# A change to a kernel

A Trainium2 kernel in Tile for eight cores. Each change is traced through the code before it is run; then its result is given, and at the end why.

## The inputs

From the reference program:

~~~python
kernel_name = 'mk_early_fusion_d1_tok_img512_r4_6033d2'
~~~

The reference program's inputs, by name, type and shape, before any split over the cores:

~~~text
x: bfloat16 [64, 3, 224, 224]
txt: bfloat16 [64, 128, 128]
L0_tok_W: bfloat16 [128, 2352]
L0_tok_b: bfloat16 [128]
L0_tok_class_token: bfloat16 [1, 128]
L0_tok_pos_embed: bfloat16 [65, 128]
L0_attn_W_qkv: bfloat16 [128, 256]
L0_attn_gn_qkv_scale: bfloat16 [256]
L0_attn_gn_qkv_bias: bfloat16 [256]
L0_attn_rel_emb: bfloat16 [32, 511]
L0_attn_gn_out_scale: bfloat16 [128]
L0_attn_gn_out_bias: bfloat16 [128]
L0_ffn_Wg: bfloat16 [128, 8]
L0_ffn_W1: bfloat16 [8, 128, 512]
L0_ffn_b1: bfloat16 [8, 512]
L0_ffn_W2: bfloat16 [8, 512, 128]
L0_ffn_b2: bfloat16 [8, 128]
~~~

## The kernel

This version passes the check below.

~~~python
import numpy as np
import ml_dtypes
from concourse import mybir, bass
AF = mybir.ActivationFunctionType
ALU = mybir.AluOpType
AX = mybir.AxisListType
F32 = mybir.dt.float32
I32 = mybir.dt.int32
BF = mybir.dt.bfloat16
L = 193
NT = 25
LI = 200
TK = 97
def input_shard_spec():
    A = ("core_a", "core_b", "hbm")
    return {"x": (A, None, None, None), "txt": (A, None, None)}
def _consts():
    p = np.arange(128)[:, None]
    n = np.arange(128)[None, :]
    ident = (p == n).astype(np.float32)
    cmat = ident - 1.0 / 128
    onesm = np.full((128, 128), 1.0 / 128, np.float32)
    maskq = (np.arange(16)[None, :] == p // 8).astype(np.float32)
    maskz = ((p % 8) == (n % 8)).astype(np.float32)
    fold = np.zeros((128, 2, 32), np.float32)
    onesp = np.zeros((128, 2, 32), np.float32)
    for hh in range(2):
        onesp[:, hh, hh * 16:hh * 16 + 16] = 1.0
        fold[np.arange(128), hh, hh * 16 + np.arange(128) // 8] = 1.0
    msub = ident.copy()
    msub[0, :] = -1.0
    msub[:, 0] = 0.0
    cb = np.concatenate([ident, cmat, onesm, maskq, maskz, fold.reshape(128, 64),
                         onesp.reshape(128, 64), msub], axis=1)
    g8 = (p // 8 == n // 8) / 8.0
    g4 = (p // 4 == n // 4) / 4.0
    h = (n % 64) // 8
    d = n % 8
    selq = (p == h * 16 + 8 + d).astype(np.float32)
    selk = (p == h * 16 + d).astype(np.float32)
    cf = np.concatenate([g8, g4, selq, selk], axis=1).astype(np.float32)
    return cb.astype(ml_dtypes.bfloat16), cf
def kernel(tc, ins, outs):
    nc = tc.nc
    out = outs[0]
    V, S, G, T = nc.vector, nc.scalar, nc.gpsimd, nc.tensor
    cb_np, cf_np = _consts()
    cb_d = nc.inline_tensor(cb_np, name="cbf16")
    hot_np = np.zeros((8, 8, 128), np.float32)
    hot_np[np.arange(8), np.arange(8), 0] = 1.0
    hot_d = nc.inline_tensor(hot_np.astype(ml_dtypes.bfloat16), name="hotrow")
    cf_d = nc.inline_tensor(cf_np, name="cf32")
    with tc.sbuf_pool(name="cst", bufs=1) as cst, \
         tc.sbuf_pool(name="wk", bufs=1) as wk, \
         tc.tile_pool(name="dr", bufs=1, space=bass.MemoryType.DRAM) as dr, \
         tc.psum_pool(name="pa", bufs=3) as pa, \
         tc.psum_pool(name="ph", bufs=2) as ph, \
         tc.psum_pool(name="po", bufs=1) as po:
        def atile(shape, dt=F32):
            return pa.tile(shape, dt, name="a", tag="a")
        def htile(shape, dt=F32):
            return ph.tile(shape, dt, name="h", tag="h")
        su_cm = tc.sbuf_pool(name="su", bufs=1)
        su = su_cm.__enter__()
        Wn = su.tile([128, 2352], BF, name="Wn")
        xt = [su.tile([84, 2, 8, 224], BF, name=f"xt{p}") for p in range(4)]
        txt = su.tile([128, 8, 128], BF, name="txt")
        cb = cst.tile([128, cb_np.shape[1]], BF, name="cb")
        cf = cst.tile([128, 512], F32, name="cf")
        wn = cst.tile([128, 8, 32], BF, name="wn")
        pos = cst.tile([65, 128], BF, name="pos")
        pr = cst.tile([16, 128], BF, name="pr")
        RX = cst.tile([128, 217], BF, name="RX")
        RV0 = cst.tile([128, 16, LI], BF, name="RV0")
        RV1 = cst.tile([65, 16, LI], BF, name="RV1")
        W1 = su.tile([128, 8, 512], BF, name="W1")
        W2 = cst.tile([128, 32, 128], BF, name="W2")
        b1 = su.tile([8, 512], BF, name="b1")
        hot = su.tile([8, 8, 128], BF, name="hot")
        wg = cst.tile([128, 8], BF, name="wg")
        rel = ins["L0_attn_rel_emb"]
        nc.sync.dma_start(out=Wn[:], in_=ins["L0_tok_W"][:, :])
        def load_x(p, eng):
            for b in range(2):
                for c in range(3):
                    eng.dma_start(out=xt[p][28 * c:28 * c + 28, b],
                                  in_=ins["x"][2 * p + b, c].rearrange("(y i) w -> i y w", i=28))
        S.dma_start(out=cb[:], in_=cb_d[:, :])
        load_x(0, nc.sync)
        S.dma_start(out=pos[:], in_=ins["L0_tok_pos_embed"][:, :])
        S.dma_start(out=txt[:, 0:2], in_=ins["txt"][0:2].rearrange("b t c -> t b c"))
        S.dma_start(out=wn[:], in_=ins["L0_attn_W_qkv"][:].rearrange("c (h t) -> c h t", h=8))
        S.dma_start(out=cf[:], in_=cf_d[:, :])
        G.dma_start(out=pr[0:1, :], in_=ins["L0_tok_class_token"][:, :])
        G.dma_start(out=pr[1:2, :], in_=ins["L0_tok_b"][:].unsqueeze(0))
        for r, nm in ((2, "L0_attn_gn_qkv_scale"), (4, "L0_attn_gn_qkv_bias")):
            v = ins[nm][:].rearrange("(o h t) -> o h t", o=1, h=8)
            dst = pr[r:r + 1, :].rearrange("o (h t) -> o h t", h=8)
            G.dma_start(out=dst[:, :, 0:8], in_=v[:, :, 8:16])
            G.dma_start(out=dst[:, :, 8:16], in_=v[:, :, 0:8])
            G.dma_start(out=pr[r + 1:r + 2, :].rearrange("o (h t) -> o h t", h=8), in_=v[:, :, 16:32])
        G.dma_start(out=pr[6:7, :], in_=ins["L0_attn_gn_out_scale"][:].unsqueeze(0))
        G.dma_start(out=pr[7:8, :], in_=ins["L0_attn_gn_out_bias"][:].unsqueeze(0))
        G.dma_start(out=pr[8:16, :], in_=ins["L0_ffn_b2"][:, :])
        for s in range(8):
            S.dma_start(out=RX[16 * s:16 * s + 16, :],
                        in_=bass.AP(tensor=rel, offset=25 * s, ap=[[511, 16], [1, 217]]))
        load_x(1, nc.sync)
        nc.sync.dma_start(out=txt[:, 2:8], in_=ins["txt"][2:8].rearrange("b t c -> t b c"))
        load_x(2, nc.sync)
        nc.sync.dma_start(out=RV0[:], in_=bass.AP(tensor=rel, offset=16 * 511, ap=[[1, 128], [511, 16], [1, LI]]))
        nc.sync.dma_start(out=RV1[:], in_=bass.AP(tensor=rel, offset=16 * 511 + 128, ap=[[1, 65], [511, 16], [1, LI]]))
        load_x(3, nc.sync)
        nc.sync.dma_start(out=W1[:], in_=ins["L0_ffn_W1"][:].rearrange("e d f -> d e f"))
        nc.sync.dma_start(out=b1[:], in_=ins["L0_ffn_b1"][:, :])
        nc.sync.dma_start(out=hot[:], in_=hot_d[:, :, :])
        nc.sync.dma_start(out=W2[:], in_=ins["L0_ffn_W2"][:].rearrange("e (k f) d -> f (e k) d", f=128))
        nc.sync.dma_start(out=wg[:], in_=ins["L0_ffn_Wg"][:, :])
        o = 0
        ident = cb[:, o:o + 128]; o += 128
        cmat = cb[:, o:o + 128]; o += 128
        onesm = cb[:, o:o + 128]; o += 128
        maskq = cb[:, o:o + 16]; o += 16
        maskz = cb[:, o:o + 128]; o += 128
        fold = cb[:, o:o + 64].rearrange("p (k m) -> p k m", k=2); o += 64
        onesp = cb[:, o:o + 64].rearrange("p (k m) -> p k m", k=2); o += 64
        msub = cb[:, o:o + 128]; o += 128
        g8, g4, selq, selk = (cf[:, 128 * k:128 * k + 128] for k in range(4))
        eps5 = cst.tile([128, 1], F32, name="eps5")
        eps4 = cst.tile([128, 1], F32, name="eps4")
        G.memset(eps5[:], 1e-5)
        G.memset(eps4[:], 1e-4)
        hT = [cst.tile([128, 2, 194], BF, name=f"hT{p}") for p in range(4)]
        LREL = [cst.tile([128, 16, LI], BF, name=f"LREL{k}") for k in range(2)]
        LQK = [cst.tile([128, 16, LI], BF, name=f"LQK{p}") for p in range(2)]
        QQ = [cst.tile([128, L], BF, name=f"QQ{p}") for p in range(4)]
        KR = [cst.tile([128, L], BF, name=f"KR{p}") for p in range(4)]
        VP0 = [cst.tile([128, 2, 8, 32], BF, name=f"VP0{p}") for p in range(4)]
        VP1 = [cst.tile([65, 2, 8, 32], BF, name=f"VP1{p}") for p in range(4)]
        for k in range(2):
            V.memset(LREL[k][:].rearrange("p a b -> p (a b)").bitcast(F32), 0.0)
        for p in range(4):
            G.memset(VP0[p][:], 0.0)
            G.memset(VP1[p][:], 0.0)
            if p < 2:
                G.memset(LQK[p][:, :, L:LI], 0.0)
            G.memset(hT[p][:, :, L:194], 0.0)
        maskqf = cst.tile([128, 16, L], BF, name="maskqf")
        G.tensor_copy(maskqf[:], maskq.unsqueeze(2).to_broadcast([128, 16, L]))
        wA = cst.tile([128, 8, 16], BF, name="wA")
        wV = cst.tile([128, 8, 16], BF, name="wV")
        wQ = cst.tile([128, 8, 8], BF, name="wQ")
        wK = cst.tile([128, 8, 8], BF, name="wK")
        G.tensor_copy(wA[:, :, 0:8], wn[:, :, 8:16])
        G.tensor_copy(wA[:, :, 8:16], wn[:, :, 0:8])
        G.tensor_copy(wV[:], wn[:, :, 16:32])
        G.tensor_copy(wQ[:], wn[:, :, 0:8])
        G.tensor_copy(wK[:], wn[:, :, 8:16])
        scr = [dr.tile([2, 128, L], BF, name=f"scr{p}") for p in range(4)]
        PT = cst.tile([128, 16], F32, name="PT")
        posT = cst.tile([128, 65], F32, name="posT")
        ps = atile([128, 1024], BF)
        T.transpose(ps[:, 0:16], pr[:], ident[0:16, 0:16])
        T.transpose(ps[:, 16:81], pos[:], ident[0:65, 0:65])
        V.tensor_copy(PT[:], ps[:, 0:16])
        V.tensor_copy(posT[:], ps[:, 16:81])
        gos, gob = PT[:, 6:7], PT[:, 7:8]
        b2c = cst.tile([128, 1], F32, name="b2c")
        V.tensor_reduce(out=b2c[:], in_=PT[:, 8:16], axis=AX.X, op=ALU.add)
        V.tensor_scalar(out=b2c[:], in0=b2c[:], scalar1=2.0, scalar2=None, op0=ALU.mult)
        WT = su.tile([84, 28, 128], BF, name="WT")
        Wv = Wn[:].rearrange("h (q j) -> h q j", j=28)
        for k in range(2):
            wp = htile([128, 2, 1024], BF)
            for j in range(14):
                T.transpose(wp[0:84, j // 7, 128 * (j % 7):128 * (j % 7) + 128], Wv[:, :, 14 * k + j], ident)
            for q in range(2):
                eng = V.tensor_copy if q == 0 else S.copy
                eng(WT[:, 14 * k + 7 * q:14 * k + 7 * q + 7, :],
                    wp[0:84, q, 0:896].rearrange("p (j h) -> p j h", j=7))
        def prep(p):
            h = hT[p]
            tp = atile([128, 1024], BF)
            for b in range(2):
                T.transpose(tp[:, 128 * b:128 * b + 128], txt[:, 2 * p + b, :], ident)
            S.copy(h[:, :, 65:L], tp[:, 0:256].rearrange("p (b t) -> p b t", b=2))
            pt = atile([128, 2, 64])
            xv = xt[p][:].rearrange("q b y (w j) -> q (b y) w j", j=28)
            for j in range(28):
                T.matmul(pt[:].rearrange("h b (y w) -> h (b y) w", w=8), lhsT=WT[:, j, :], rhs=xv[:, :, :, j],
                         start=(j == 0), stop=(j == 27))
            V.scalar_tensor_tensor(out=h[:, :, 1:65], in0=pt[:], scalar=PT[:, 1:2],
                                   in1=posT[:, 1:65].unsqueeze(1).to_broadcast([128, 2, 64]),
                                   op0=ALU.add, op1=ALU.mult)
            V.tensor_tensor(out=h[:, :, 0:1], in0=PT[:, 0:1].unsqueeze(1).to_broadcast([128, 2, 1]),
                            in1=posT[:, 0:1].unsqueeze(1).to_broadcast([128, 2, 1]), op=ALU.mult)
            yield
            hc = atile([128, 2, L])
            T.matmul(hc[:], lhsT=cmat, rhs=h[:, :, 0:L], start=True, stop=True)
            sq = su.tile([128, 2, L], BF, name="sq", tag="sq", bufs=1)
            S.activation(sq[:], hc[:], AF.Square)
            va = atile([128, 2, L])
            T.matmul(va[:], lhsT=onesm, rhs=sq[:], start=True, stop=True)
            rs = su.tile([128, 2, L], F32, name="rs", tag="rs", bufs=1)
            S.activation(rs[:], va[:], AF.Ln, bias=eps5[:])
            S.activation(rs[:], rs[:], AF.Exp, scale=-0.5)
            xl = su.tile([128, 2, L], BF, name="xl", tag="xl", bufs=2)
            V.tensor_tensor(out=xl[:], in0=hc[:], in1=rs[:], op=ALU.mult)
            yield
            av = htile([128, 2, 512])
            T.matmul(av[:, 0, 0:386].rearrange("p (b t) -> p b t", b=2), lhsT=wA[:].rearrange("c h e -> c (h e)"), rhs=xl[:], start=True, stop=True)
            T.matmul(av[:, 1, 0:386].rearrange("p (b t) -> p b t", b=2), lhsT=wV[:].rearrange("c h e -> c (h e)"), rhs=xl[:, :, ::-1], start=True, stop=True)
            qk = atile([128, 2, L])
            for b in range(2):
                T.matmul(qk[64 * b:64 * b + 64, 0], lhsT=wQ[:].rearrange("c h e -> c (h e)"), rhs=xl[:, b, :], start=True, stop=True)
            for b in range(2):
                T.matmul(qk[64 * b:64 * b + 64, 1], lhsT=wK[:].rearrange("c h e -> c (h e)"), rhs=xl[:, b, ::-1], start=True, stop=True)
            st = wk.tile([128, 4, 6], F32, name="st", tag="st", bufs=2)
            mv = wk.tile([128, 4, 3], F32, name="mv", tag="mv", bufs=2)
            for k in range(4):
                V.bn_stats(out=st[:, k], in_=av[:, k // 2, L * (k % 2):L * (k % 2) + L])
            for k in range(4):
                V.bn_aggr(out=mv[:, k, 0:2], in_=st[:, k])
            V.tensor_tensor(out=mv[:, :, 2], in0=mv[:, :, 0], in1=mv[:, :, 0], op=ALU.mult)
            gp = atile([128, 64])
            T.matmul(gp[:, 0:12], lhsT=g8, rhs=mv[:].rearrange("p a b -> p (a b)"), start=True, stop=True)
            gs = wk.tile([128, 4, 3], F32, name="gs", tag="gs", bufs=2)
            V.tensor_copy(gs[:].rearrange("p a b -> p (a b)"), gp[:, 0:12])
            vg = wk.tile([128, 4], F32, name="vg", tag="vg", bufs=2)
            m2 = wk.tile([128, 4], F32, name="m2", tag="m2", bufs=2)
            V.tensor_tensor(out=m2[:], in0=gs[:, :, 0], in1=gs[:, :, 0], op=ALU.mult)
            V.tensor_tensor(out=vg[:], in0=gs[:, :, 1], in1=gs[:, :, 2], op=ALU.add)
            V.tensor_tensor(out=vg[:], in0=vg[:], in1=m2[:], op=ALU.subtract)
            S.activation(vg[:], vg[:], AF.Ln, bias=eps4[:])
            S.activation(vg[:], vg[:], AF.Exp, scale=-0.5)
            ac = wk.tile([128, 4, 2], F32, name="ac", tag="ac", bufs=2)
            V.tensor_tensor(out=ac[:, :, 0].rearrange("p (k b) -> p k b", k=2), in0=vg[:].rearrange("p (k b) -> p k b", k=2),
                            in1=PT[:, 2:4].unsqueeze(2).to_broadcast([128, 2, 2]), op=ALU.mult)
            V.tensor_tensor(out=m2[:], in0=gs[:, :, 0], in1=ac[:, :, 0], op=ALU.mult)
            V.tensor_tensor(out=ac[:, :, 1].rearrange("p (k b) -> p k b", k=2),
                            in0=PT[:, 4:6].unsqueeze(2).to_broadcast([128, 2, 2]),
                            in1=m2[:].rearrange("p (k b) -> p k b", k=2), op=ALU.subtract)
            gq = atile([128, 64])
            T.matmul(gq[:, 0:4], lhsT=selq, rhs=ac[:, 0:2].rearrange("p a b -> p (a b)"), start=True, stop=True)
            T.matmul(gq[:, 4:8], lhsT=selk, rhs=ac[:, 0:2].rearrange("p a b -> p (a b)"), start=True, stop=True)
            aq = wk.tile([128, 2, 2], F32, name="aq", tag="aq", bufs=2)
            gqv = gq[:, 0:8].rearrange("p (q b c) -> p q b c", q=2, b=2)
            V.tensor_copy(aq[0:64], gqv[0:64, :, 0])
            V.tensor_copy(aq[64:128], gqv[64:128, :, 1])
            yield
            qn = su.tile([128, 2, L], BF, name="qn", tag="qn", bufs=2)
            for b in range(2):
                V.tensor_scalar(out=qn[:, b], in0=av[:, 0, L * b:L * b + L], scalar1=ac[:, b, 0:1], scalar2=ac[:, b, 1:2],
                                op0=ALU.mult, op1=ALU.add)
            nc.sync.dma_start(out=scr[p][:].rearrange("b c t -> c b t"), in_=qn[:])
            S.activation(QQ[p][:], qk[:, 0], AF.Identity, bias=aq[:, 0, 1:2], scale=aq[:, 0, 0:1])
            V.tensor_scalar(out=KR[p][:], in0=qk[:, 1], scalar1=aq[:, 1, 0:1], scalar2=aq[:, 1, 1:2], op0=ALU.mult, op1=ALU.add)
            vn = su.tile([128, 2, L], BF, name="vn", tag="vn", bufs=2)
            for b in range(2):
                S.activation(vn[:, b], av[:, 1, L * b:L * b + L], AF.Identity, bias=ac[:, 2 + b, 1:2], scale=ac[:, 2 + b, 0:1])
            vp = atile([128, 4, 128], BF)
            for b in range(2):
                T.transpose(vp[:, b], vn[:, b, 0:128], ident)
                T.transpose(vp[0:65, 2 + b], vn[:, b, 128:L], ident)
            for b in range(2):
                for (dst, src) in ((VP0[p], vp[:, b]), (VP1[p], vp[0:65, 2 + b])):
                    for hh in range(2):
                        V.tensor_copy(dst[:, b].rearrange("p (g k) m -> p g k m", k=2)[:, :, hh, 16 * hh:16 * hh + 16],
                                      src.rearrange("p (g k d) -> p g k d", k=2, d=16)[:, :, hh])
            yield
        def fill(p):
            for s in range(8):
                ni = min(25, L - 25 * s)
                nc.sync.dma_start(out=LREL[p % 2][16 * s:16 * s + 16, :, 25 * s:25 * s + ni],
                                  in_=scr[p][:, :, 25 * s:25 * s + ni].rearrange("b (h e) t -> e (b h) t", e=16))
            V.tensor_tensor(out=LQK[p % 2][:, :, 0:L], in0=QQ[p][:].unsqueeze(1).to_broadcast([128, 16, L]), in1=maskqf[:], op=ALU.mult)
        def attn_logits(p, LS):
            lrel = LREL[p % 2][:].rearrange("p n i -> p (n i)").rearrange("p (n a) -> p n a", a=NT)
            lqk = LQK[p % 2][:].rearrange("p n i -> p (n i)").rearrange("p (n a) -> p n a", a=NT)
            for g in range(13):
                n = min(2, NT - 2 * g)
                ps = atile([128, 2, L])
                for k in range(n):
                    a = 2 * g + k
                    T.matmul(ps[:, k], lhsT=lrel[:, :, a], rhs=RX[:, a:a + L], start=True, stop=False)
                    T.matmul(ps[:, k], lhsT=lqk[:, :, a], rhs=KR[p][:], start=False, stop=True)
                mx = wk.tile([128, 2], F32, name="mx", tag="mx", bufs=3)
                V.tensor_reduce(out=mx[:, 0:n], in_=ps[:, 0:n], axis=AX.X, op=ALU.max)
                V.tensor_tensor(out=LS[:, 2 * g:2 * g + n], in0=ps[:, 0:n],
                                in1=mx[:, 0:n].unsqueeze(2).to_broadcast([128, n, L]), op=ALU.subtract)
                yield
        def attn_exp(LS, E):
            for lo, hi in ((0, 8), (8, 16), (16, NT)):
                S.activation(E[:, lo:hi].rearrange("p a j -> p (a j)"), LS[:, lo:hi].rearrange("p a j -> p (a j)"), AF.Exp)
        rv0 = RV0[:].rearrange("p d u -> p (d u)").rearrange("p (n a) -> p n a", a=NT)
        rv1 = RV1[:].rearrange("p d u -> p (d u)").rearrange("p (n a) -> p n a", a=NT)
        def newton(v, n, np_):
            y = wk.tile([128, 8], F32, name="ny", tag="ny", bufs=2)
            t = wk.tile([128, 8], F32, name="nt", tag="nt", bufs=2)
            Y, Tm = y[0:np_, 0:n], t[0:np_, 0:n]
            V.tensor_scalar(out=Tm.bitcast(I32), in0=v.bitcast(I32), scalar1=1, scalar2=None, op0=ALU.logical_shift_right)
            V.tensor_scalar(out=Y.bitcast(I32), in0=Tm.bitcast(I32), scalar1=-1.0, scalar2=float(0x5F3759DF), op0=ALU.mult, op1=ALU.add)
            for _ in range(3):
                V.tensor_tensor(out=Tm, in0=Y, in1=Y, op=ALU.mult)
                V.scalar_tensor_tensor(out=Tm, in0=Tm, scalar=-0.5, in1=v, op0=ALU.mult, op1=ALU.mult)
                V.scalar_tensor_tensor(out=Y, in0=Tm, scalar=1.5, in1=Y, op0=ALU.add, op1=ALU.mult)
            return y
        def attn_out(p, E, h2, wt):
            ET0 = wk.tile([128, NT, 128], BF, name="ET0", tag="ET0")
            ET1 = wk.tile([65, NT, 128], BF, name="ET1", tag="ET1")
            Z = wk.tile([128, NT, 128], BF, name="Z", tag="Z")
            for q in range(7):
                n = min(4, NT - 4 * q)
                ep = atile([128, 8, 128], BF)
                for k in range(n):
                    T.transpose(ep[:, k], E[:, 4 * q + k, 0:128], ident)
                    T.transpose(ep[0:65, 4 + k], E[:, 4 * q + k, 128:L], ident)
                V.tensor_copy(ET0[:, 4 * q:4 * q + n], ep[:, 0:n])
                V.tensor_copy(ET1[:, 4 * q:4 * q + n], ep[0:65, 4:4 + n])
                yield
                wp = atile([128, 4, 128])
                for k in range(n):
                    a = 4 * q + k
                    T.matmul(wp[:, k], lhsT=rv0[:, :, a], rhs=ET0[:, a], start=True, stop=False)
                    T.matmul(wp[:, k], lhsT=rv1[:, :, a], rhs=ET1[:, a], start=False, stop=True)
                V.tensor_tensor(out=Z[:, 4 * q:4 * q + n], in0=wp[:, 0:n],
                                in1=maskz.unsqueeze(1).to_broadcast([128, n, 128]), op=ALU.mult)
                yield
            st = wk.tile([128, 2, 6], F32, name="st2", tag="st2", bufs=2)
            mv = wk.tile([128, 2, 3], F32, name="mv2", tag="mv2", bufs=2)
            O = wk.tile([128, 2, LI], F32, name="O", tag="O", bufs=1)
            for b in range(2):
                av = atile([128, 512])
                for r, c0 in ((0, 0), (1, LI)):
                    for kc in range(3 if r == 0 else 2):
                        for hh in range(2):
                            for g in range(4):
                                h = 2 * g + hh
                                bh = b * 8 + h
                                if kc == 2:
                                    lhsT, src = fold[:, hh], Z
                                elif r == 0:
                                    lhsT, src = (VP0[p][:, b, h], ET0) if kc == 0 else (VP1[p][:, b, h], ET1)
                                else:
                                    lhsT, src = (onesp[:, hh], ET0) if kc == 0 else (onesp[0:65, hh], ET1)
                                T.matmul(av[32 * g:32 * g + 32, c0:c0 + LI].rearrange("p (s a) -> p a s", a=NT),
                                         lhsT=lhsT, rhs=src[:, :, 8 * bh:8 * bh + 8],
                                         start=(r == 0 and kc == 0 and hh == 0), stop=True,
                                         skip_group_check=True, tile_position=(0, 32 * g))
                rc = wk.tile([128, LI], F32, name="rc", tag="rc", bufs=2)
                V.reciprocal(out=rc[:], in_=av[:, LI:2 * LI])
                V.tensor_tensor(out=O[:, b], in0=av[:, 0:LI], in1=rc[:], op=ALU.mult)
                V.bn_stats(out=st[:, b], in_=O[:, b, 0:L])
                V.bn_aggr(out=mv[:, b, 0:2], in_=st[:, b])
                yield
            V.tensor_tensor(out=mv[:, :, 2], in0=mv[:, :, 0], in1=mv[:, :, 0], op=ALU.mult)
            gp = atile([128, 64])
            T.matmul(gp[:, 0:6], lhsT=g4, rhs=mv[:].rearrange("p a b -> p (a b)"), start=True, stop=True)
            gs = wk.tile([128, 2, 3], F32, name="gs2", tag="gs2", bufs=2)
            V.tensor_copy(gs[:].rearrange("p a b -> p (a b)"), gp[:, 0:6])
            vg = wk.tile([128, 2], F32, name="vg2", tag="vg2", bufs=2)
            m2 = wk.tile([128, 2], F32, name="m22", tag="m22", bufs=2)
            V.tensor_tensor(out=m2[:], in0=gs[:, :, 0], in1=gs[:, :, 0], op=ALU.mult)
            V.tensor_tensor(out=vg[:], in0=gs[:, :, 1], in1=gs[:, :, 2], op=ALU.add)
            V.scalar_tensor_tensor(out=vg[:], in0=vg[:], scalar=1e-4, in1=m2[:], op0=ALU.add, op1=ALU.subtract)
            y = newton(vg[:], 2, 128)
            av_ = wk.tile([128, 2], F32, name="ga", tag="ga", bufs=2)
            cv_ = wk.tile([128, 2], F32, name="gc", tag="gc", bufs=2)
            V.tensor_scalar(out=av_[:], in0=y[:, 0:2], scalar1=gos, scalar2=None, op0=ALU.mult)
            V.tensor_tensor(out=m2[:], in0=gs[:, :, 0], in1=av_[:], op=ALU.mult)
            V.tensor_scalar(out=cv_[:], in0=m2[:], scalar1=-1.0, scalar2=gob, op0=ALU.mult, op1=ALU.add)
            yield
            tmp = wk.tile([128, 2, L], F32, name="tmp", tag="tmp", bufs=1)
            for b in range(2):
                V.tensor_scalar(out=tmp[:, b], in0=O[:, b, 0:L], scalar1=av_[:, b:b + 1], scalar2=cv_[:, b:b + 1], op0=ALU.mult, op1=ALU.add)
            V.tensor_tensor(out=h2[:, :, 0:L], in0=tmp[:], in1=hT[p][:, :, 0:L], op=ALU.add)
            V.memset(h2[:, :, L:194], 0.0)
            yield
            tp = atile([128, 4, 128], BF)
            lg = po.tile([128, 64], F32, name="lg", tag="o")
            for b in range(2):
                for k in range(2):
                    T.transpose(tp[0:TK, 2 * b + k], h2[:, b, k::2], ident)
                    T.matmul(lg[0:TK, 8 * (2 * b + k):8 * (2 * b + k) + 8], lhsT=h2[:, b, k::2], rhs=wgc[:], start=True, stop=True)
            st4 = wk.tile([128, 4, 6], F32, name="st4", tag="st4", bufs=2)
            mv4 = wk.tile([128, 4, 2], F32, name="mv4", tag="mv4", bufs=2)
            t8 = wk.tile([128, 4, 8], F32, name="t8", tag="t8", bufs=2)
            for k in range(4):
                V.bn_stats(out=st4[0:TK, k], in_=tp[0:TK, k])
            for k in range(4):
                V.bn_aggr(out=mv4[0:TK, k], in_=st4[0:TK, k])
            for k in range(4):
                V.max(out=t8[0:TK, k], in_=lg[0:TK, 8 * k:8 * k + 8])
            vv = wk.tile([128, 4], F32, name="vv", tag="vv", bufs=2)
            V.tensor_scalar(out=vv[0:TK], in0=mv4[0:TK, :, 1], scalar1=1e-5, scalar2=None, op0=ALU.add)
            y = newton(vv[0:TK], 4, TK)
            dl = wk.tile([128, 4], F32, name="dl", tag="dl", bufs=2)
            V.tensor_tensor(out=dl[0:TK], in0=t8[0:TK, :, 0], in1=t8[0:TK, :, 1], op=ALU.subtract)
            V.tensor_tensor(out=dl[0:TK], in0=dl[0:TK], in1=y[0:TK, 0:4], op=ALU.mult)
            th = wk.tile([128, 4], F32, name="th", tag="th", bufs=2)
            S.activation(th[0:TK], dl[0:TK], AF.Tanh, scale=0.5)
            rp = wk.tile([128, 2, 4], F32, name="rp", tag="rp", bufs=2)
            for i, sg in ((0, 0.5), (1, -0.5)):
                V.tensor_scalar(out=rp[0:TK, i], in0=th[0:TK], scalar1=sg, scalar2=0.5, op0=ALU.mult, op1=ALU.add)
            V.tensor_tensor(out=rp[0:TK], in0=rp[0:TK], in1=y[0:TK, 0:4].unsqueeze(1).to_broadcast([TK, 2, 4]), op=ALU.mult)
            yield
            wi = wk.tile([128, 2, 4, 128], BF, name="wi", tag="wi", bufs=1)
            V.memset(wi[0:TK, :, :, 0:1], 1.0)
            for i in range(2):
                for k in range(4):
                    V.tensor_scalar(out=wi[0:TK, i, k, 1:128], in0=tp[0:TK, k, 1:128], scalar1=mv4[0:TK, k, 0:1],
                                    scalar2=rp[0:TK, i, k:k + 1], op0=ALU.subtract, op1=ALU.mult)
            yield
            wtp = atile([128, 8, TK + 1], BF)
            for i in range(2):
                for k in range(4):
                    T.transpose(wtp[:, 4 * i + k, 0:TK], wi[0:TK, i, k], ident[0:TK, 0:TK])
            V.tensor_copy(wt[:].rearrange("p i (k t) -> p (i k) t", k=4), wtp[:, :, 0:TK])
            yield
        W1p = cst.tile([128, 8, 512], BF, name="W1p")
        wgc = cst.tile([128, 8], BF, name="wgc")
        def prep_ffn():
            ps = atile([128, 64])
            T.matmul(ps[:, 0:8], lhsT=cmat, rhs=wg[:], start=True, stop=True)
            V.tensor_copy(wgc[:], ps[:, 0:8])
            for e in range(8):
                ps = atile([128, 512])
                T.matmul(ps[:], lhsT=msub, rhs=W1[:, e], start=True, stop=False)
                T.matmul(ps[:], lhsT=hot[:, e], rhs=b1[:], start=False, stop=True)
                S.copy(W1p[:, e], ps[:])
                yield
        NC4 = 4 * TK
        def ffn(p, wt, h2, snd):
            acc = po.tile([128, NC4], F32, name="acc", tag="o")
            for ft in range(32):
                hp = htile([128, 2, 512])
                for i in range(2):
                    T.matmul(hp[:, i, 0:NC4], lhsT=W1p[:, ft // 4, 128 * (ft % 4):128 * (ft % 4) + 128], rhs=wt[:, i], start=True, stop=True)
                hb = ff.tile([128, 2, NC4], BF, name="hb", tag="hb", bufs=4)
                S.activation(hb[:], hp[:, :, 0:NC4], AF.Gelu)
                hs = ff.tile([128, NC4], BF, name="hs", tag="hs", bufs=4)
                if ft % 4 == 3:
                    for i in range(2):
                        T.matmul(acc[:], lhsT=W2[:, ft], rhs=hb[:, i], start=(ft == 0 and i == 0), stop=(ft == 31 and i == 1))
                else:
                    G.tensor_tensor(out=hs[:], in0=hb[:, 0], in1=hb[:, 1], op=ALU.add)
                    T.matmul(acc[:], lhsT=W2[:, ft], rhs=hs[:], start=(ft == 0), stop=(ft == 31))
                yield
            oT = ff.tile([128, 2, 2, TK], BF, name="oT", tag="oT", bufs=2)
            V.scalar_tensor_tensor(out=oT[:].rearrange("p b k t -> p (b k) t"), in0=acc[:].rearrange("p (k t) -> p k t", k=4), scalar=b2c[:],
                                   in1=h2p(h2),
                                   op0=ALU.add, op1=ALU.add)
            op = atile([128, 4, 128], BF)
            for k in range(4):
                T.transpose(op[0:TK, k], oT[:, k // 2, k % 2], ident)
            V.tensor_copy(snd[:], op[0:TK].rearrange("p k c -> p (k c)"))
            yield
        hperm = {}
        def h2p(h2):
            return hperm[id(h2)][:]
        def store(p, snd, rcv):
            with tc.collective(replica_groups=[list(range(8))], shared_outs=[rcv[:]], sems=1) as cc:
                (sem,) = cc.sems
                inc = cc.remote_dma_broadcast_einops(rcv[:], snd[:], remote_sem=sem, repeat="R p f -> S p R f")
                cc.wait_inc(sem, inc, acquire=[rcv[:]])
            ov = out[:].rearrange("(r q) t c -> q t r c", q=8)
            for b in range(2):
                src = rcv[:, :, 256 * b:256 * b + 256]
                dst = ov[2 * p + b]
                nc.sync.dma_start(out=dst[0:192].rearrange("(t k) r c -> t r k c", k=2).rearrange("t r k c -> t r (k c)"), in_=src[0:96])
                nc.sync.dma_start(out=dst[192:193], in_=src[96:97, :, 0:128])
        def run(*gens):
            gens = [iter(g) for g in gens]
            while gens:
                for g in list(gens):
                    try:
                        next(g)
                    except StopIteration:
                        gens.remove(g)
        def mix(main, side, ratio):
            acc = 0.0
            side_live = True
            for _ in main:
                acc += ratio
                while acc >= 1.0 and side_live:
                    acc -= 1.0
                    try:
                        next(side)
                    except StopIteration:
                        side_live = False
            for _ in side:
                pass
        h2s = [cst.tile([128, 2, 194], BF, name=f"h2_{p}") for p in range(2)]
        hps = [cst.tile([128, 4, TK], BF, name=f"hp_{p}") for p in range(2)]
        wts = [cst.tile([128, 2, NC4], BF, name=f"wt_{p}") for p in range(2)]
        for k in range(2):
            hperm[id(h2s[k])] = hps[k]
        def attn(p):
            LS = wk.tile([128, NT, L], F32, name="LS", tag="LS")
            E = wk.tile([128, NT, L], BF, name="E", tag="E")
            yield from attn_logits(p, LS)
            attn_exp(LS, E)
            yield
            yield from attn_out(p, E, h2s[p % 2], wts[p % 2])
            h2 = h2s[p % 2]
            for b in range(2):
                G.tensor_copy(hps[p % 2][:, 2 * b:2 * b + 2, :], h2[:, b].rearrange("p (t k) -> p k t", k=2))
            yield
        run(prep(0))
        fill(0)
        run(prep(1))
        fill(1)
        run(attn(0), prep_ffn())
        run(prep(2))
        run(prep(3))
        su_cm.__exit__(None, None, None)
        ff_cm = tc.sbuf_pool(name="ff", bufs=1, reuse_waits="tile")
        ff = ff_cm.__enter__()
        snds = [ff.tile([TK, 512], BF, name=f"snd{p}") for p in range(4)]
        rcvs = [ff.tile([TK, 8, 512], BF, name=f"rcv{p}") for p in range(4)]
        for p in range(4):
            f = ffn(p, wts[p % 2], h2s[p % 2], snds[p])
            if p < 2:
                fill(p + 2)
            if p < 3:
                mix(f, attn(p + 1), 1.1)
            else:
                run(f)
            store(p, snds[p], rcvs[p])
        ff_cm.__exit__(None, None, None)
~~~

## The check

Each version is built for the chip and then run in the instruction-level simulator with its race detector on. The run must end, and the outputs must be finite and agree with the reference within bounds. A version can fail by a data race, a semaphore race, a deadlock, NaN or inf, wrong values, a read of memory that it has not written, or a refusal by the build. The simulator fills memory that was never written with NaN and refuses most reads of bytes that still belong to an earlier tile. Tile gives a tile its slot at its first write; tiles of one tag take their slots in the order in which the code first writes them, while other ready work may be reordered; a deadlock over slots is found when the kernel is built.

## Change 1, to the kernel above

~~~diff
--- before.py
+++ after.py
@@ -38,7 +38,9 @@
     d = n % 8
     selq = (p == h * 16 + 8 + d).astype(np.float32)
     selk = (p == h * 16 + d).astype(np.float32)
-    cf = np.concatenate([g8, g4, selq, selk], axis=1).astype(np.float32)
+    selb = [(p // 8 == b * 8 + n // 16).astype(np.float32) for b in range(2)]
+    masks = (np.arange(8)[None, :] == p % 8).astype(np.float32)
+    cf = np.concatenate([g8, g4, selq, selk] + selb + [masks], axis=1).astype(np.float32)
     return cb.astype(ml_dtypes.bfloat16), cf
 def kernel(tc, ins, outs):
     nc = tc.nc
@@ -66,7 +68,7 @@
         xt = [su.tile([84, 2, 8, 224], BF, name=f"xt{p}") for p in range(4)]
         txt = su.tile([128, 8, 128], BF, name="txt")
         cb = cst.tile([128, cb_np.shape[1]], BF, name="cb")
-        cf = cst.tile([128, 512], F32, name="cf")
+        cf = cst.tile([128, 776], F32, name="cf")
         wn = cst.tile([128, 8, 32], BF, name="wn")
         pos = cst.tile([65, 128], BF, name="pos")
         pr = cst.tile([16, 128], BF, name="pr")
@@ -91,6 +93,7 @@
         S.dma_start(out=txt[:, 0:2], in_=ins["txt"][0:2].rearrange("b t c -> t b c"))
         S.dma_start(out=wn[:], in_=ins["L0_attn_W_qkv"][:].rearrange("c (h t) -> c h t", h=8))
         S.dma_start(out=cf[:], in_=cf_d[:, :])
+        G.dma_start(out=wg[:], in_=ins["L0_ffn_Wg"][:, :])
         G.dma_start(out=pr[0:1, :], in_=ins["L0_tok_class_token"][:, :])
         G.dma_start(out=pr[1:2, :], in_=ins["L0_tok_b"][:].unsqueeze(0))
         for r, nm in ((2, "L0_attn_gn_qkv_scale"), (4, "L0_attn_gn_qkv_bias")):
@@ -115,7 +118,6 @@
         nc.sync.dma_start(out=b1[:], in_=ins["L0_ffn_b1"][:, :])
         nc.sync.dma_start(out=hot[:], in_=hot_d[:, :, :])
         nc.sync.dma_start(out=W2[:], in_=ins["L0_ffn_W2"][:].rearrange("e (k f) d -> f (e k) d", f=128))
-        nc.sync.dma_start(out=wg[:], in_=ins["L0_ffn_Wg"][:, :])
         o = 0
         ident = cb[:, o:o + 128]; o += 128
         cmat = cb[:, o:o + 128]; o += 128
@@ -126,6 +128,13 @@
         onesp = cb[:, o:o + 64].rearrange("p (k m) -> p k m", k=2); o += 64
         msub = cb[:, o:o + 128]; o += 128
         g8, g4, selq, selk = (cf[:, 128 * k:128 * k + 128] for k in range(4))
+        selb = [cf[:, 512:640], cf[:, 640:768]]
+        masks = cf[:, 768:776]
+        nhalf = cst.tile([128, 4], F32, name="nhalf")
+        G.memset(nhalf[:], -0.5)
+        onec = cst.tile([128, 1], BF, name="onec")
+        G.memset(onec[:], 1.0)
+        S.preload_act_table_set("natural_log_exp_and_others")
         eps5 = cst.tile([128, 1], F32, name="eps5")
         eps4 = cst.tile([128, 1], F32, name="eps4")
         G.memset(eps5[:], 1e-5)
@@ -178,6 +187,8 @@
                 eng = V.tensor_copy if q == 0 else S.copy
                 eng(WT[:, 14 * k + 7 * q:14 * k + 7 * q + 7, :],
                     wp[0:84, q, 0:896].rearrange("p (j h) -> p j h", j=7))
+        def rsqrt(v, np_, n):
+            G.tensor_tensor(out=v, in0=v, in1=nhalf[0:np_, 0:n], op=ALU.pow)
         def prep(p):
             h = hT[p]
             tp = atile([128, 1024], BF)
@@ -230,9 +241,8 @@
             m2 = wk.tile([128, 4], F32, name="m2", tag="m2", bufs=2)
             V.tensor_tensor(out=m2[:], in0=gs[:, :, 0], in1=gs[:, :, 0], op=ALU.mult)
             V.tensor_tensor(out=vg[:], in0=gs[:, :, 1], in1=gs[:, :, 2], op=ALU.add)
-            V.tensor_tensor(out=vg[:], in0=vg[:], in1=m2[:], op=ALU.subtract)
-            S.activation(vg[:], vg[:], AF.Ln, bias=eps4[:])
-            S.activation(vg[:], vg[:], AF.Exp, scale=-0.5)
+            V.scalar_tensor_tensor(out=vg[:], in0=vg[:], scalar=1e-4, in1=m2[:], op0=ALU.add, op1=ALU.subtract)
+            rsqrt(vg[:], 128, 4)
             ac = wk.tile([128, 4, 2], F32, name="ac", tag="ac", bufs=2)
             V.tensor_tensor(out=ac[:, :, 0].rearrange("p (k b) -> p k b", k=2), in0=vg[:].rearrange("p (k b) -> p k b", k=2),
                             in1=PT[:, 2:4].unsqueeze(2).to_broadcast([128, 2, 2]), op=ALU.mult)
@@ -290,25 +300,14 @@
                                 in1=mx[:, 0:n].unsqueeze(2).to_broadcast([128, n, L]), op=ALU.subtract)
                 yield
         def attn_exp(LS, E):
-            for lo, hi in ((0, 8), (8, 16), (16, NT)):
-                S.activation(E[:, lo:hi].rearrange("p a j -> p (a j)"), LS[:, lo:hi].rearrange("p a j -> p (a j)"), AF.Exp)
+            S.activation(E[:].rearrange("p a j -> p (a j)"), LS[:].rearrange("p a j -> p (a j)"), AF.Exp)
         rv0 = RV0[:].rearrange("p d u -> p (d u)").rearrange("p (n a) -> p n a", a=NT)
         rv1 = RV1[:].rearrange("p d u -> p (d u)").rearrange("p (n a) -> p n a", a=NT)
-        def newton(v, n, np_):
-            y = wk.tile([128, 8], F32, name="ny", tag="ny", bufs=2)
-            t = wk.tile([128, 8], F32, name="nt", tag="nt", bufs=2)
-            Y, Tm = y[0:np_, 0:n], t[0:np_, 0:n]
-            V.tensor_scalar(out=Tm.bitcast(I32), in0=v.bitcast(I32), scalar1=1, scalar2=None, op0=ALU.logical_shift_right)
-            V.tensor_scalar(out=Y.bitcast(I32), in0=Tm.bitcast(I32), scalar1=-1.0, scalar2=float(0x5F3759DF), op0=ALU.mult, op1=ALU.add)
-            for _ in range(3):
-                V.tensor_tensor(out=Tm, in0=Y, in1=Y, op=ALU.mult)
-                V.scalar_tensor_tensor(out=Tm, in0=Tm, scalar=-0.5, in1=v, op0=ALU.mult, op1=ALU.mult)
-                V.scalar_tensor_tensor(out=Y, in0=Tm, scalar=1.5, in1=Y, op0=ALU.add, op1=ALU.mult)
-            return y
         def attn_out(p, E, h2, wt):
             ET0 = wk.tile([128, NT, 128], BF, name="ET0", tag="ET0")
             ET1 = wk.tile([65, NT, 128], BF, name="ET1", tag="ET1")
             Z = wk.tile([128, NT, 128], BF, name="Z", tag="Z")
+            RB = wk.tile([128, 2, LI], F32, name="RB", tag="RB")
             for q in range(7):
                 n = min(4, NT - 4 * q)
                 ep = atile([128, 8, 128], BF)
@@ -326,30 +325,39 @@
                 V.tensor_tensor(out=Z[:, 4 * q:4 * q + n], in0=wp[:, 0:n],
                                 in1=maskz.unsqueeze(1).to_broadcast([128, n, 128]), op=ALU.mult)
                 yield
+            sm = atile([128, 2, 256])
+            for a in range(NT):
+                T.matmul(sm[:, 0, a:a + 1], lhsT=ET0[:, a], rhs=onec[:], start=True, stop=False)
+                T.matmul(sm[:, 0, a:a + 1], lhsT=ET1[:, a], rhs=onec[0:65], start=False, stop=True)
+            rr = wk.tile([128, NT], F32, name="rr", tag="rr", bufs=2)
+            V.reciprocal(out=rr[:], in_=sm[:, 0, 0:NT])
+            rm = wk.tile([128, 8, NT], F32, name="rm", tag="rm", bufs=1)
+            G.tensor_tensor(out=rm[:], in0=rr[:].unsqueeze(1).to_broadcast([128, 8, NT]),
+                            in1=masks.unsqueeze(2).to_broadcast([128, 8, NT]), op=ALU.mult)
+            rb = atile([128, 2, 256])
+            for b in range(2):
+                T.matmul(rb[:, b, 0:LI], lhsT=selb[b], rhs=rm[:].rearrange("p s a -> p (s a)"), start=True, stop=True)
+            S.copy(RB[:], rb[:, :, 0:LI])
+            yield
             st = wk.tile([128, 2, 6], F32, name="st2", tag="st2", bufs=2)
             mv = wk.tile([128, 2, 3], F32, name="mv2", tag="mv2", bufs=2)
             O = wk.tile([128, 2, LI], F32, name="O", tag="O", bufs=1)
             for b in range(2):
-                av = atile([128, 512])
-                for r, c0 in ((0, 0), (1, LI)):
-                    for kc in range(3 if r == 0 else 2):
-                        for hh in range(2):
-                            for g in range(4):
-                                h = 2 * g + hh
-                                bh = b * 8 + h
-                                if kc == 2:
-                                    lhsT, src = fold[:, hh], Z
-                                elif r == 0:
-                                    lhsT, src = (VP0[p][:, b, h], ET0) if kc == 0 else (VP1[p][:, b, h], ET1)
-                                else:
-                                    lhsT, src = (onesp[:, hh], ET0) if kc == 0 else (onesp[0:65, hh], ET1)
-                                T.matmul(av[32 * g:32 * g + 32, c0:c0 + LI].rearrange("p (s a) -> p a s", a=NT),
-                                         lhsT=lhsT, rhs=src[:, :, 8 * bh:8 * bh + 8],
-                                         start=(r == 0 and kc == 0 and hh == 0), stop=True,
-                                         skip_group_check=True, tile_position=(0, 32 * g))
-                rc = wk.tile([128, LI], F32, name="rc", tag="rc", bufs=2)
-                V.reciprocal(out=rc[:], in_=av[:, LI:2 * LI])
-                V.tensor_tensor(out=O[:, b], in0=av[:, 0:LI], in1=rc[:], op=ALU.mult)
+                av = atile([128, 256])
+                for kc in range(3):
+                    for hh in range(2):
+                        for g in range(4):
+                            h = 2 * g + hh
+                            bh = b * 8 + h
+                            if kc == 2:
+                                lhsT, src = fold[:, hh], Z
+                            else:
+                                lhsT, src = (VP0[p][:, b, h], ET0) if kc == 0 else (VP1[p][:, b, h], ET1)
+                            T.matmul(av[32 * g:32 * g + 32, 0:LI].rearrange("p (s a) -> p a s", a=NT),
+                                     lhsT=lhsT, rhs=src[:, :, 8 * bh:8 * bh + 8],
+                                     start=(kc == 0 and hh == 0), stop=True,
+                                     skip_group_check=True, tile_position=(0, 32 * g))
+                V.tensor_tensor(out=O[:, b], in0=av[:, 0:LI], in1=RB[:, b], op=ALU.mult)
                 V.bn_stats(out=st[:, b], in_=O[:, b, 0:L])
                 V.bn_aggr(out=mv[:, b, 0:2], in_=st[:, b])
                 yield
@@ -363,10 +371,10 @@
             V.tensor_tensor(out=m2[:], in0=gs[:, :, 0], in1=gs[:, :, 0], op=ALU.mult)
             V.tensor_tensor(out=vg[:], in0=gs[:, :, 1], in1=gs[:, :, 2], op=ALU.add)
             V.scalar_tensor_tensor(out=vg[:], in0=vg[:], scalar=1e-4, in1=m2[:], op0=ALU.add, op1=ALU.subtract)
-            y = newton(vg[:], 2, 128)
+            rsqrt(vg[:], 128, 2)
             av_ = wk.tile([128, 2], F32, name="ga", tag="ga", bufs=2)
             cv_ = wk.tile([128, 2], F32, name="gc", tag="gc", bufs=2)
-            V.tensor_scalar(out=av_[:], in0=y[:, 0:2], scalar1=gos, scalar2=None, op0=ALU.mult)
+            V.tensor_scalar(out=av_[:], in0=vg[:], scalar1=gos, scalar2=None, op0=ALU.mult)
             V.tensor_tensor(out=m2[:], in0=gs[:, :, 0], in1=av_[:], op=ALU.mult)
             V.tensor_scalar(out=cv_[:], in0=m2[:], scalar1=-1.0, scalar2=gob, op0=ALU.mult, op1=ALU.add)
             yield
@@ -377,7 +385,7 @@
             V.memset(h2[:, :, L:194], 0.0)
             yield
             tp = atile([128, 4, 128], BF)
-            lg = po.tile([128, 64], F32, name="lg", tag="o")
+            lg = atile([128, 64])
             for b in range(2):
                 for k in range(2):
                     T.transpose(tp[0:TK, 2 * b + k], h2[:, b, k::2], ident)
@@ -393,24 +401,22 @@
                 V.max(out=t8[0:TK, k], in_=lg[0:TK, 8 * k:8 * k + 8])
             vv = wk.tile([128, 4], F32, name="vv", tag="vv", bufs=2)
             V.tensor_scalar(out=vv[0:TK], in0=mv4[0:TK, :, 1], scalar1=1e-5, scalar2=None, op0=ALU.add)
-            y = newton(vv[0:TK], 4, TK)
+            rsqrt(vv[0:TK], TK, 4)
             dl = wk.tile([128, 4], F32, name="dl", tag="dl", bufs=2)
             V.tensor_tensor(out=dl[0:TK], in0=t8[0:TK, :, 0], in1=t8[0:TK, :, 1], op=ALU.subtract)
-            V.tensor_tensor(out=dl[0:TK], in0=dl[0:TK], in1=y[0:TK, 0:4], op=ALU.mult)
+            V.tensor_tensor(out=dl[0:TK], in0=dl[0:TK], in1=vv[0:TK, 0:4], op=ALU.mult)
             th = wk.tile([128, 4], F32, name="th", tag="th", bufs=2)
             S.activation(th[0:TK], dl[0:TK], AF.Tanh, scale=0.5)
             rp = wk.tile([128, 2, 4], F32, name="rp", tag="rp", bufs=2)
             for i, sg in ((0, 0.5), (1, -0.5)):
                 V.tensor_scalar(out=rp[0:TK, i], in0=th[0:TK], scalar1=sg, scalar2=0.5, op0=ALU.mult, op1=ALU.add)
-            V.tensor_tensor(out=rp[0:TK], in0=rp[0:TK], in1=y[0:TK, 0:4].unsqueeze(1).to_broadcast([TK, 2, 4]), op=ALU.mult)
-            yield
+            V.tensor_tensor(out=rp[0:TK], in0=rp[0:TK], in1=vv[0:TK, 0:4].unsqueeze(1).to_broadcast([TK, 2, 4]), op=ALU.mult)
             wi = wk.tile([128, 2, 4, 128], BF, name="wi", tag="wi", bufs=1)
             V.memset(wi[0:TK, :, :, 0:1], 1.0)
             for i in range(2):
                 for k in range(4):
                     V.tensor_scalar(out=wi[0:TK, i, k, 1:128], in0=tp[0:TK, k, 1:128], scalar1=mv4[0:TK, k, 0:1],
                                     scalar2=rp[0:TK, i, k:k + 1], op0=ALU.subtract, op1=ALU.mult)
-            yield
             wtp = atile([128, 8, TK + 1], BF)
             for i in range(2):
                 for k in range(4):
@@ -420,9 +426,6 @@
         W1p = cst.tile([128, 8, 512], BF, name="W1p")
         wgc = cst.tile([128, 8], BF, name="wgc")
         def prep_ffn():
-            ps = atile([128, 64])
-            T.matmul(ps[:, 0:8], lhsT=cmat, rhs=wg[:], start=True, stop=True)
-            V.tensor_copy(wgc[:], ps[:, 0:8])
             for e in range(8):
                 ps = atile([128, 512])
                 T.matmul(ps[:], lhsT=msub, rhs=W1[:, e], start=True, stop=False)
@@ -432,20 +435,29 @@
         NC4 = 4 * TK
         def ffn(p, wt, h2, snd):
             acc = po.tile([128, NC4], F32, name="acc", tag="o")
+            pend = []
+            def mm2():
+                ft, srcs = pend.pop(0)
+                for k, src in enumerate(srcs):
+                    T.matmul(acc[:], lhsT=W2[:, ft], rhs=src, start=(ft == 0 and k == 0),
+                             stop=(ft == 31 and k == len(srcs) - 1))
             for ft in range(32):
                 hp = htile([128, 2, 512])
                 for i in range(2):
                     T.matmul(hp[:, i, 0:NC4], lhsT=W1p[:, ft // 4, 128 * (ft % 4):128 * (ft % 4) + 128], rhs=wt[:, i], start=True, stop=True)
-                hb = ff.tile([128, 2, NC4], BF, name="hb", tag="hb", bufs=4)
+                if len(pend) > 2:
+                    mm2()
+                hb = ff.tile([128, 2, NC4], BF, name="hb", tag="hb", bufs=5)
                 S.activation(hb[:], hp[:, :, 0:NC4], AF.Gelu)
-                hs = ff.tile([128, NC4], BF, name="hs", tag="hs", bufs=4)
                 if ft % 4 == 3:
-                    for i in range(2):
-                        T.matmul(acc[:], lhsT=W2[:, ft], rhs=hb[:, i], start=(ft == 0 and i == 0), stop=(ft == 31 and i == 1))
+                    pend.append((ft, (hb[:, 0], hb[:, 1])))
                 else:
+                    hs = ff.tile([128, NC4], BF, name="hs", tag="hs", bufs=5)
                     G.tensor_tensor(out=hs[:], in0=hb[:, 0], in1=hb[:, 1], op=ALU.add)
-                    T.matmul(acc[:], lhsT=W2[:, ft], rhs=hs[:], start=(ft == 0), stop=(ft == 31))
+                    pend.append((ft, (hs[:],)))
                 yield
+            while pend:
+                mm2()
             oT = ff.tile([128, 2, 2, TK], BF, name="oT", tag="oT", bufs=2)
             V.scalar_tensor_tensor(out=oT[:].rearrange("p b k t -> p (b k) t"), in0=acc[:].rearrange("p (k t) -> p k t", k=4), scalar=b2c[:],
                                    in1=h2p(h2),
@@ -488,12 +500,10 @@
                         next(side)
                     except StopIteration:
                         side_live = False
-            for _ in side:
-                pass
-        h2s = [cst.tile([128, 2, 194], BF, name=f"h2_{p}") for p in range(2)]
-        hps = [cst.tile([128, 4, TK], BF, name=f"hp_{p}") for p in range(2)]
-        wts = [cst.tile([128, 2, NC4], BF, name=f"wt_{p}") for p in range(2)]
-        for k in range(2):
+        h2s = [cst.tile([128, 2, 194], BF, name=f"h2_{p}") for p in range(3)]
+        hps = [cst.tile([128, 4, TK], BF, name=f"hp_{p}") for p in range(3)]
+        wts = [cst.tile([128, 2, NC4], BF, name=f"wt_{p}") for p in range(3)]
+        for k in range(3):
             hperm[id(h2s[k])] = hps[k]
         def attn(p):
             LS = wk.tile([128, NT, L], F32, name="LS", tag="LS")
@@ -501,30 +511,39 @@
             yield from attn_logits(p, LS)
             attn_exp(LS, E)
             yield
-            yield from attn_out(p, E, h2s[p % 2], wts[p % 2])
-            h2 = h2s[p % 2]
-            for b in range(2):
-                G.tensor_copy(hps[p % 2][:, 2 * b:2 * b + 2, :], h2[:, b].rearrange("p (t k) -> p k t", k=2))
-            yield
+            yield from attn_out(p, E, h2s[p % 3], wts[p % 3])
+            h2 = h2s[p % 3]
+            for b in range(2):
+                G.tensor_copy(hps[p % 3][:, 2 * b:2 * b + 2, :], h2[:, b].rearrange("p (t k) -> p k t", k=2))
+            if p == 1:
+                fill(3)
+            done.add(p)
+            yield
+        done = set()
+        ps = atile([128, 64])
+        T.matmul(ps[:, 0:8], lhsT=cmat, rhs=wg[:], start=True, stop=True)
+        V.tensor_copy(wgc[:], ps[:, 0:8])
         run(prep(0))
         fill(0)
         run(prep(1))
         fill(1)
-        run(attn(0), prep_ffn())
+        run(attn(0))
+        run(prep_ffn())
         run(prep(2))
+        fill(2)
         run(prep(3))
         su_cm.__exit__(None, None, None)
         ff_cm = tc.sbuf_pool(name="ff", bufs=1, reuse_waits="tile")
         ff = ff_cm.__enter__()
         snds = [ff.tile([TK, 512], BF, name=f"snd{p}") for p in range(4)]
         rcvs = [ff.tile([TK, 8, 512], BF, name=f"rcv{p}") for p in range(4)]
+        def chain():
+            for p in range(1, 4):
+                yield from attn(p)
+        side = chain()
         for p in range(4):
-            f = ffn(p, wts[p % 2], h2s[p % 2], snds[p])
-            if p < 2:
-                fill(p + 2)
-            if p < 3:
-                mix(f, attn(p + 1), 1.1)
-            else:
-                run(f)
+            while p not in done:
+                next(side)
+            mix(ffn(p, wts[p % 3], h2s[p % 3], snds[p]), side, 1.15)
             store(p, snds[p], rcvs[p])
         ff_cm.__exit__(None, None, None)
~~~

### Trace

1. Hunks in order.
 - `_consts`: adds `selb` (2×128 columns) and `masks` (8); `cf` is 512+256+8 = 776 wide, and the tile becomes `[128, 776]`.
 - `wg` load moves from the sync queue to the G queue, early.
 - New cst tiles `nhalf`, `onec`; a table preload call.
 - `rsqrt`: G `tensor_tensor` with `ALU.pow`. It replaces Ln/Exp in `prep` and `newton` in `attn_out`.
 - `attn_exp`: one activation over 25·193 = 4825 elements.
 - `attn_out`: row sums by `onec` matmuls (`sm`), then `rr`, `rm`, `rb`, `RB`; the `onesp` half of `av` goes.
 - `lg` moves from tag `o` to tag `a`; two yields removed.
 - `wgc` computation moves before `prep(0)`; `prep_ffn` now runs alone.
 - `ffn`: second matmuls delayed through `pend`; `hb`, `hs` bufs 4→5.
 - `mix` no longer drains its side; `h2s`, `hps`, `wts` become three; one `chain()` of attentions; fills move.

2. Are the new constants written before use? The `cf` DMA fills all 776 columns. Slices 512:640, 640:768 and 768:776 match the concatenation order. `nhalf` is fully memset to -0.5 and `onec` to 1.0. `wg` is loaded before its only reader, the matmul into `wgc`. `wgc` exists before any `attn` reads it.

3. Does the normalisation keep its layout? `lrel` flattens 16·200 into n=128 by a=25, so row n = bh·8+s, and query i = 25s+a. ET0's last index is therefore 8·bh+s. `sm[:, 0, a]` is the sum over 128+65 = 193 keys. `rm[p,s',a]` is `rr[p,a]` where p%8 = s', otherwise 0. `selb[b][p,c]` is 1 where p//8 = 8b + c//16. For b=1, c=37, s=3, a=4: head 2, p//8 = 10, and only p=83 survives the mask, giving `rr[83,4]` in column 3·25+4 = 79. The `av` row for head h=2g+hh, element d is 32g+16hh+d = 16h+d, and its column view `(s a)` agrees. The values equal the former denominators, inverted.

4. Do the single-column groups clear each other? For each a, start=True on ET0 is followed at once by start=False on ET1. The Trainium skill's PSUM page says a first matmul clears bits over the whole bank but not data. Column 0 is finished before column 1 clears, up to a=24, and V reads only 0:25. `rb` has two one-matmul groups in disjoint columns; S reads exactly 0:200 of each. `sm` and `rb` are 2·256·4 = 2048 bytes, one bank each.

5. In `av`, does removal of r=1 break flags? Each 32-row quadrant g gets start on kc=0, hh=0 first, then five accumulating matmuls over the same 200 columns. The start lines touch different quadrants, so no other sum is cleared.

6. Operand legality. `rsqrt` on G reads and writes SBUF only (`vg`, `vv`, `nhalf`). `rm` on G reads SBUF `rr` and `masks`. `RB` is read by V as a second SBUF input beside PSUM `av`, so only one PSUM input. The fp32 matmul `selb`×`rm` has the dtype pair of `g8`×`mv`. `vg` gets +1e-4 before the power, `vv` +1e-5, so the base is positive. Whether the builder accepts `pow` on G, and the preload call's name, is not shown on any page; this leaves a residual doubt for H.

7. PSUM space: pa 3 banks, ph 2×2, po 1, which is 8. Can tag `a` block? `tp` and `lg` hold two slots, `wtp` takes the third. The removed yields mean the other generator's `op` cannot come between. In the sums step, `sm` is released after `rr` and `rb` after `RB`. In `prep`, `qk`, `gp`, `gq` remain three, and runs alone. Every wait points to earlier code.

8. SBUF per partition, in bytes. cst: 91940 (cf 3104, RX 434, RV 12800, W2 8192, LREL and LQK 25600, VP 8192, maskqf 6176, W1p 8192, triple buffers 9312, hT 3104, QQ/KR 3088, the rest 3746). wk: LS 19300, E 9650, ET0/ET1/Z 19200, RB 1600, rr 200, rm 800, O 1600, tmp 1544, wi 2048, small tiles 1496: 57438. su: 60804 (xt 28672, W1 8192, WT 7168, Wn 4704, the rest 12068). Sum 210182 against about 208 KiB, about 212,800: about 2,600 spare. Rounding each buffer to 32 bytes adds about 1658, leaving roughly 1,000. It fits, tightly. ff is 4096+32768+7760+3880+1552 = 50056, below su.

9. Delayed matmuls. At ft=0,1,2 `pend` grows to 3. At ft=3 `mm2` pops 0 with start true, then appends the pair for 3. At ft=31 it pops 28; the final drain does 29, 30, 31, stop only on the second source of 31. Could slots of `hb` deadlock? At ft=5, `hb` can take the slot of 0, long released by G's add; the pair of 3 holds its slot only until `mm2` for 3, which is issued at ft=6. `hs` skips ft%4=3 and its five slots outlast three pending. The `acc` of the next p waits for the `oT` read, which is earlier code.

10. Side chain. One `attn` has 13+1+14+1+2+1+1+1+1 = 35 yields. `ffn` has 33, and 33·1.15 = 37.95 gives 37 steps. After `ffn(0)`: attention 1 done, two steps of 2. After `ffn(1)`: about 74, attention 2 done at 70. After `ffn(2)`: 105 passed, attention 3 done. At p=3 `side` is exhausted; `mix` catches StopIteration, and `while p not in done` does not call next.

11. Can attention 3 overwrite `wts[0]` too early? Its writes come in `ffn(2)`, after all of `ffn(0)` is emitted; Tile orders the WAR. `h2s` and `hps` index 0 likewise, and `hperm` covers all three.

12. Fills. `fill(2)` follows `prep(2)` and `attn(0)`, the last reader of LREL[0] and LQK[0]. `fill(3)` sits at the end of attention 1, after its logits on index 1, and `scr[3]`, `QQ[3]` were produced by `prep(3)`. Pads beyond 193 stay zero. `W1`, `b1`, `hot` are consumed by `prep_ffn` before su exits.

13. G now sits between V and PE: sm (PE) → rr (V) → rm (G) → rb (PE). G's `hs` adds wait on Gelu of an earlier `hp`. All edges follow code order, so no cycle arises. Tile's dependency tracking also covers the Pool-to-Pool case the GPSIMD page warns of; each element stays on its partition.

14. Weighing: no certain fault was met. The riskiest new access is the attention-3 reuse of slot 0 of the triple buffers, closed by `wts[p % 3]` being rewritten only after the whole of `ffn(0)`. Remaining doubt is the builder's view of `pow` on G and the narrow SBUF margin. A pass is forecast.

Verdict before the run: it passes the check (chance of passing: 79 in 100).

### Result

The version passed the check.

## Why change 1 passed

A near version produced NaN or inf:

~~~text
concourse.bass_interp.WorkerFailure: Worker process crashed during simulation: 1 (exit code 1), 2 (exit code 1), 3 (exit code 1), 4 (exit code 1), 5 (exit code 1), 6 (exit code 1), 7 (exit code 1), 8 (exit code 1)
Worker 1 raised bass_rust.NonfiniteError: scr2_252 has 4608 nan elements, 100%
(The other workers' errors are in this exception's `raised`, and on stderr.)
~~~

From that version to this one (the hunks that bear on the fault; 5 others are left out):

~~~diff
--- before.py
+++ after.py
@@ -515,11 +512,16 @@
             attn_exp(LS, E)
             yield
-            yield from attn_out(p, E, h2s[p % 2], wts[p % 2])
-            h2 = h2s[p % 2]
-            for b in range(2):
-                G.tensor_copy(hps[p % 2][:, 2 * b:2 * b + 2, :], h2[:, b].rearrange("p (t k) -> p k t", k=2))
-            if p < 2:
-                fill(p + 2)
-            yield
+            yield from attn_out(p, E, h2s[p % 3], wts[p % 3])
+            h2 = h2s[p % 3]
+            for b in range(2):
+                G.tensor_copy(hps[p % 3][:, 2 * b:2 * b + 2, :], h2[:, b].rearrange("p (t k) -> p k t", k=2))
+            if p == 1:
+                fill(3)
+            done.add(p)
+            yield
+        done = set()
+        ps = atile([128, 64])
+        T.matmul(ps[:, 0:8], lhsT=cmat, rhs=wg[:], start=True, stop=True)
+        V.tensor_copy(wgc[:], ps[:, 0:8])
         run(prep(0))
         fill(0)
@@ -529,4 +531,5 @@
         run(prep_ffn())
         run(prep(2))
+        fill(2)
         run(prep(3))
         su_cm.__exit__(None, None, None)
~~~

The tightest place is the order of `fill` against `prep`. `fill(p)` reads `scr[p]` and `QQ[p]`, which only `prep(p)` writes. Tile derives dependencies from code order, so a read placed before its writer has nothing to wait for. Here `fill(2)` follows `run(prep(2))`. `fill(3)` sits behind `if p == 1:` in `attn(1)`, which first runs from `chain()`, after `run(prep(3))`. `fill(2)` also follows `run(attn(0))`, the last earlier reader of `LREL[0]`.

The near version had `if p < 2: fill(p + 2)` inside `attn`. `attn(0)` runs before `prep(2)`, so `fill(2)` read `scr2` while nothing had written it, and the simulator's NaN was still there. The message fits exactly: `scr2_252` has 4608 elements, all NaN. The last piece, s=7, has ni = 193 − 175 = 18, and 2·128·18 = 4608; the other pieces would be 6400. That `QQ[2]` was equally unwritten in that `fill` follows from the code, though the message does not name it. The rule comes from the code and the message.

The differing lines for `wg` and the triple buffers do not touch `scr2`. Whether two buffers with this loop would have passed once `fill` was placed right was not run.

The trace in hindsight. Step 12 decided it: it places `fill(2)` after `prep(2)`, the exact order the near version broke, and `fill(3)` after `prep(3)`. No step that bears on the result is false; step 1 is loose where it says that `rsqrt` replaces Ln/Exp in `prep`, because only the pair on `vg` goes and the pair on `rs` stays. Recounts agree: 35 yields per attention, up to 37 side steps per `ffn`, 210182 bytes of SBUF with about 2,600 spare, and 8 PSUM banks. The last step named reuse of slot 0 as the riskiest access; the near run shows the `fill` order was the place that breaks, but step 12 had already closed it. The pass settles, for the builder and simulator, step 6's doubt about `pow` on G and the preload call, and step 8's narrow space. Those two rested on unprinted builder behaviour, and step 8's rounding of about 1658 bytes was an estimate. It settles neither for the chip.

To carry over. When a change moves a prefetch such as `fill(p + 2)` into a generator, list in code order when that generator runs and when the producer of the buffer is emitted, for each index. A tracker that works from code order cannot make a read wait for a writer that comes later.
